# A change to a kernel

A Trainium2 kernel in raw Bass for eight cores. Each change is traced through the code before it is run; then its result is given, and at the end why.

## The inputs

From the reference program:

~~~python
kernel_name = 'mk_seq_preln_d1_jaxref_2048_1afed4'
def setup_inputs(seed: int = 0):
    np.random.seed(seed)
    _w = jnp.asarray
    def _L0_attn_setup():
        import jax, jax.numpy as jnp
        import numpy as np
        HEADS = 16
        key = jax.random.key(seed)
        ks = jax.random.split(key, 5)
        B, T, D = (2, 2048, 2048)
        s = 0.02
        return {'x': jax.random.normal(ks[0], (B, T, D), dtype=jnp.float32), 'Wq': jax.random.normal(ks[1], (D, D), dtype=jnp.float32) * s, 'Wk': jax.random.normal(ks[2], (D, D), dtype=jnp.float32) * s, 'Wv': jax.random.normal(ks[3], (D, D), dtype=jnp.float32) * s, 'Wo': jax.random.normal(ks[4], (D, D), dtype=jnp.float32) * s}
    _L0_attn_in = _L0_attn_setup()
    def _L0_ffn_setup():
        import jax, jax.numpy as jnp
        import numpy as np
        NORM_EPS = 1e-05
        def _quant_input(x):
            s = 127.0 / jnp.clip(jnp.max(jnp.abs(x), axis=-1, keepdims=True), 1e-05, None)
            return jnp.clip(jnp.round(x * s), -128.0, 127.0) / s
        def _rmsnorm(x, w, eps):
            return x * jax.lax.rsqrt(jnp.mean(x * x, axis=-1, keepdims=True) + eps) * w
        key = jax.random.key(seed)
        k0, k1, k2 = jax.random.split(key, 3)
        dim, hidden = (2048, 5632)
        x = jax.random.normal(k0, (4, 2048, dim), dtype=jnp.float32)
        w13 = jax.random.normal(k1, (2 * hidden, dim), dtype=jnp.float32) * 0.02
        w2 = jax.random.normal(k2, (dim, hidden), dtype=jnp.float32) * 0.02
        norm_w = jnp.ones((hidden,), dtype=jnp.float32)
        return {'x': x, 'w13': w13, 'w2': w2, 'norm_w': norm_w}
    _L0_ffn_in = _L0_ffn_setup()
    _d = {
        "L0_attn_x": _L0_attn_in["x"],
        "L0_attn_Wq": _L0_attn_in["Wq"],
        "L0_attn_Wk": _L0_attn_in["Wk"],
        "L0_attn_Wv": _L0_attn_in["Wv"],
        "L0_attn_Wo": _L0_attn_in["Wo"],
        "L0_ffn_w13": _L0_ffn_in["w13"],
        "L0_ffn_w2": _L0_ffn_in["w2"],
        "L0_ffn_norm_w": _L0_ffn_in["norm_w"],
    }
    _x0 = _d["L0_attn_x"]
    _d["L0_attn_x"] = jax.random.normal(jax.random.fold_in(jax.random.key(seed), 1), (4, 2048, 2048), dtype=_x0.dtype)
    del _x0
    return _d
~~~

## The kernel

This version passes the check below. Parts that the changes do not touch are left out, as marked.

~~~python
import contextlib
import numpy as np
import concourse.bass as bass
import concourse.mybir as mybir
from concourse.alu_op_type import AluOpType
from concourse.bass_utils import run_bass_kernel_spmd
F32 = mybir.dt.float32
BF16 = mybir.dt.bfloat16
AF = mybir.ActivationFunctionType
AX = mybir.AxisListType
ADD = AluOpType.add
SUB = AluOpType.subtract
MUL = AluOpType.mult
MAXOP = AluOpType.max
EPS = 1e-5
MAGIC = 12582912.0
RSCALE = 1.0 / 32.0
T, D, H, F = 2048, 2048, 16, 5632
TQ = T // 2
NB = T // 128
NQB = TQ // 128
DC = D // 128
FB = F // 128
NP = FB // 11
ISC = 1.0 / float(np.sqrt(T))
KIB = 1024
BASE = 16512
STEPS = []
# ... lines 29 to 32 left out
NS = len(STEPS)
FIRST = [k for k in range(NS) if STEPS[k][1] == STEPS[k][0] * 128]
PRE = []
for _b in range(NB):
    PRE.append([("V", 0, _b)])
    if _b % 4 == 3:
        PRE[_b].append(("K", 0, _b // 4))
        if _b // 4 < 2:
            PRE[_b].append(("Q", 0, _b // 4))
MAIN = []
for _h in range(H):
    m = []
    if _h < H - 1:
        m += [("K", _h + 1, 0), ("K", _h + 1, 2), ("Q", _h + 1, 0),
              ("Q", _h + 1, 1), ("K", _h + 1, 1), ("K", _h + 1, 3)]
        if _h % 4 == 0:
            m.insert(1, ("S", _h // 4, 0))
        g = _h // 4
        if g < 3 and _h % 4 < 3:
            lo, hi = ((0, 6), (6, 11), (11, 16))[_h % 4]
            m += [("V", g + 1, b) for b in range(lo, hi)]
    else:
        m += [("O", 0, 0), ("O", 1, 0)]
    MAIN.append(m)
UNITS = {"V": 16, "K": 16, "Q": 16, "S": 14, "O": 15}
TILES = [x for seg in PRE for x in seg] + [x for m in MAIN for x in m]
INDEX = {x: n for n, x in enumerate(TILES)}
def last_index(kind, a):
    return max(n for x, n in INDEX.items() if x[0] == kind and x[1] == a)
def fill_counts(h):
    total = sum(UNITS[x[0]] for x in MAIN[h])
    return [(k + 1) * total // NS - k * total // NS for k in range(NS)]
def tiles_done(h, k):
    upto = sum(fill_counts(h)[:k + 1])
    before = upto - fill_counts(h)[k]
    out, at = [], 0
    for x in MAIN[h]:
        at += UNITS[x[0]]
        if before < at <= upto:
            out.append(x)
    return out
FT = [(0, 0), (1, 0), (0, 1), (1, 1)]
# ... lines 75 to 77 left out
NT = len(FT)
LAST_OF_HALF = [max(t for t in range(NT) if FT[t][1] == hf) for hf in range(2)]
LAST_OF_FB = [max(t for t in range(NT) if FT[t][0] == fb) for fb in range(FB)]
def build_program():
    nc = bass.Bass("TRN2", target_bir_lowering=False)
    xt_d = nc.dram_tensor("xt", [T, D], F32, kind="ExternalInput").ap()
    wqk_d = nc.dram_tensor("wqk", [H, 128, 2 * D], F32, kind="ExternalInput").ap()
    wv_d = nc.dram_tensor("wv", [4, 128, DC * 512], F32, kind="ExternalInput").ap()
    wo_d = nc.dram_tensor("wo", [4, 128, DC * 512], F32, kind="ExternalInput").ap()
    w13_d = nc.dram_tensor("w13", [FB, 128, 2 * D], F32, kind="ExternalInput").ap()
    w2_d = nc.dram_tensor("w2", [4, 128, FB * 512], F32, kind="ExternalInput").ap()
    nw_d = nc.dram_tensor("nw", [128, FB], F32, kind="ExternalInput").ap()
    id_d = nc.dram_tensor("ident", [128, 128], F32, kind="ExternalInput").ap()
    mask_d = nc.dram_tensor("masks", [128, 256], F32, kind="ExternalInput").ap()
    out_d = nc.dram_tensor("out", [TQ, D], F32, kind="ExternalOutput").ap()
    x1sp_d = nc.dram_tensor("x1sp", [TQ, D], F32, kind="ExternalOutput").ap()
    def place(name, offset, cols, dtype):
        return nc.alloc_sbuf_tensor_at(name, [128, cols], dtype, offset=BASE + offset)
# ... lines 96 to 98 left out
    onesb = place("onesb", 1792, 128, BF16)
# ... lines 100 to 127 left out
    att = place("att", 68 * KIB, H * TQ, BF16)
    vt = [place("vt0", 100 * KIB, NB * 512, BF16), place("vt1", 132 * KIB, NB * 512, BF16)]
    wv = place("wv_sb", 116 * KIB, DC * 512, BF16)
    wqk = [place(f"wqk{i}", (148 + 8 * i) * KIB, 2 * D, BF16) for i in range(2)]
    qf = [place(f"qf{i}", (164 + 2 * i) * KIB, TQ, BF16) for i in range(2)]
    kf = [place(f"kf{i}", (168 + 4 * i) * KIB, T, BF16) for i in range(2)]
    pvu = [place(f"pvu{i}", (176 + 2 * i) * KIB, 512, F32) for i in range(2)]
    zs = [place(f"zs{i}", (180 + 2 * i) * KIB, 512, F32) for i in range(2)]
    rz = [place(f"rz{i}", (184 + 2 * i) * KIB, 512, F32) for i in range(2)]
    eb = [place(f"eb{i}", (188 + 2 * i) * KIB, 1024, BF16) for i in range(3)]
    xin = [place(f"xin{i}", (68 + 8 * i) * KIB, D, F32) for i in range(3)]
    xhat = [place(f"xhat{i}", (92 + 4 * i) * KIB, D, BF16) for i in range(2)]
    wo = [place("wo0", 100 * KIB, DC * 512, BF16), place("wo1", 116 * KIB, DC * 512, BF16),
          place("wo2", 36 * KIB, DC * 512, BF16), place("wo3", 52 * KIB, DC * 512, BF16)]
# ... lines 142 to 160 left out
    PS = es.enter_context(nc.psum_tensor("PS", [128, 4096], F32))
    PSb = PS[:].bitcast(BF16)
    sem = lambda name: es.enter_context(nc.semaphore(name))
    def bank(b, w=512):
        return PS[:, b * 512: b * 512 + w]
# ... lines 166 to 171 left out
    d_wqk = [sem(f"d_wqk{i}") for i in range(2)]
    d_wo = [sem(f"d_wo{i}") for i in range(4)]
# ... lines 174 to 176 left out
    d_w2 = [sem(f"d_w2{i}") for i in range(8)]
    d_x1r = [sem(f"d_x1r{i}") for i in range(8)]
    d_out = [sem(f"d_out{i}") for i in range(8)]
    g_acc = sem("g_acc")
    a_sd = sem("a_sd")
    a_xh = sem("a_xh")
    a_pj = sem("a_pj")
    a_exp = sem("a_exp")
# ... lines 185 to 192 left out
    v_rs = sem("v_rs")
    v_ev = sem("v_ev")
    v_mask = sem("v_mask")
    v_pvu = sem("v_pvu")
    v_att = sem("v_att")
    v_wo = sem("v_wo")
    v_st2 = sem("v_st2")
# ... lines 200 to 212 left out
    p_pj = sem("p_pj")
    p_s = sem("p_s")
    p_pv = sem("p_pv")
    p_wo = sem("p_wo")
# ... lines 217 to 222 left out
    NPASS = 4
    AHEAD, FIRST_RUN, LAST_RUN = 10, 4, 11
    def out_tile(idx):
        p, b = divmod(idx, 8)
        return 2 * (p // 2) + b // 4, (p % 2) * 4 + b % 4
    def pass_order(p):
        if p == 0:
            order = [(f, b) for f in range(AHEAD) for b in range(4)]
            order += [(f, b) for f in range(AHEAD) for b in (4, 5)]
            order += [(f, b) for f in range(AHEAD) for b in (6, 7)]
        else:
            order = [(f, b) for b in range(8) for f in range(FIRST_RUN)]
        order += [(f, b) for f in range(AHEAD if p == 0 else FIRST_RUN, FB - LAST_RUN)
                  for b in range(8)]
        return order + [(f, b) for b in range(8) for f in range(FB - LAST_RUN, FB)]
    blk = es.enter_context(nc.Block())
    @blk.sync
    def sync_program(sy):
# ... lines 241 to 243 left out
        for b in range(1, NB):
            if b >= 3:
                sy.wait_ge(a_xh, b - 2)
            if b == 4:
                sy.dma_start(identf[:], id_d[:]).then_inc(d_const, 16)
                sy.dma_start(masks[:], mask_d[:]).then_inc(d_const, 16)
                sy.dma_start(nw[:], nw_d[:]).then_inc(d_const, 16)
            sy.dma_start(xin[b % 3][:], xt_d[b * 128:(b + 1) * 128, :]).then_inc(d_x[b % 3], 16)
        sy.wait_ge(p_pj, max(last_index("K", H - 1), last_index("Q", H - 1)) + 1)
        for tc in range(2):
            sy.dma_start(x1s[tc][:], xt_d[tc * 128:(tc + 1) * 128, :]).then_inc(d_xr[tc], 16)
        sy.wait_ge(p_s, H * NS)
        sy.dma_start(x1s[2][:], xt_d[256:384, :]).then_inc(d_xr[2], 16)
        for tc in range(NQB):
            sy.wait_ge(v_wo, 4 * tc + 4)
# ... lines 259 to 284 left out
    def gpsimd_program(g):
        g.dma_start(identb[:], id_d[:]).then_inc(d_constb, 16)
        for q in range(4):
            g.dma_start(wv[:, q * 2048:(q + 1) * 2048],
                        wv_d[0][:, q * 2048:(q + 1) * 2048]).then_inc(d_wv0[q], 16)
        g.dma_start(wqk[0][:], wqk_d[0]).then_inc(d_wqk[0], 16)
        g.wait_ge(p_pj, 8)
        g.dma_start(wqk[1][:], wqk_d[1]).then_inc(d_wqk[1], 16)
        g.wait_ge(p_pj, last_index("V", 0) + 1)
        g.dma_start(wv[:], wv_d[1]).then_inc(d_wv, 16)
        for h in range(2, H):
            g.wait_ge(p_pj, max(last_index("K", h - 2), last_index("Q", h - 2)) + 1)
            g.dma_start(wqk[h % 2][:], wqk_d[h]).then_inc(d_wqk[h % 2], 16)
            if h in (4, 8):
                g.wait_ge(p_pj, last_index("V", h // 4) + 1)
                g.dma_start(wv[:], wv_d[h // 4 + 1]).then_inc(d_wv, 16)
            if h == 12:
                g.wait_ge(p_pj, last_index("V", 3) + 1)
                g.dma_start(wo[1][:], wo_d[1]).then_inc(d_wo[1], 16)
            if h == 13:
                g.wait_ge(p_pv, 12 * NS)
                g.dma_start(wo[0][:], wo_d[0]).then_inc(d_wo[0], 16)
        g.wait_ge(p_pj, max(last_index("K", H - 1), last_index("Q", H - 1)) + 1)
        g.dma_start(wo[2][:], wo_d[2]).then_inc(d_wo[2], 16)
        g.dma_start(wo[3][:], wo_d[3]).then_inc(d_wo[3], 16)
        g.wait_ge(p_pv, H * NS)
        g.dma_start(slab[0][:], w13_d[0]).then_inc(d_w13[0], 16)
        g.wait_ge(v_att, 2 * H)
        g.dma_start(slab[1][:], w13_d[1]).then_inc(d_w13[1], 16)
        g.wait_ge(p_t2, 2 * NQB)
        g.dma_start(slab[2][:], w13_d[2]).then_inc(d_w13[2], 16)
        g.dma_start(slab[3][:], w13_d[3]).then_inc(d_w13[3], 16)
        def load_w2(q, el, k):
            g.dma_start(w2s[4 * el + k][:], w2_d[2 * q + el][:, k * 5632:(k + 1) * 5632]
                        ).then_inc(d_w2[4 * el + k], 16)
# ... lines 320 to 355 left out
    def tensor_program(t):
        def project(n):
            kind, a, b = TILES[n]
            pb = n % 2
            if n >= 2:
                t.wait_ge(a_pj, n - 1)
            if kind == "V":
                if a > 0:
                    t.wait_ge(d_wv, 16 * a)
                else:
                    t.wait_ge(v_ev, 2 * b + 2)
                for c in range(DC):
                    if a == 0 and c % 4 == 0:
                        t.wait_ge(d_wv0[c // 4], 16)
                    ins = t.matmul(bank(pb), lnx[:, c * T + b * 128:c * T + b * 128 + 128],
                                   wv[:, c * 512:c * 512 + 512], start=(c == 0), stop=(c == DC - 1))
                    if c == DC - 1:
                        ins.then_inc(p_pj, 1)
                    yield
            elif kind in ("K", "Q"):
                t.wait_ge(d_wqk[a % 2], 16 * (a // 2 + 1))
                if a == 0:
                    t.wait_ge(v_ev, 8 * b + 8)
                w0 = D if kind == "K" else 0
                for c in range(DC):
                    ins = t.matmul(bank(pb), wqk[a % 2][:, w0 + c * 128:w0 + c * 128 + 128],
                                   lnx[:, c * T + b * 512:c * T + b * 512 + 512],
                                   start=(c == 0), stop=(c == DC - 1))
                    if c == DC - 1:
                        ins.then_inc(p_pj, 1)
                    yield
            elif kind == "S":
                t.wait_ge(a_pj, last_index("V", a) + 1)
                k = 0
                for hh in range(4):
                    for i in range(1, NQB):
                        for blkno in (i, NQB + i):
                            ins = t.matmul(PS[:, pb * 512 + hh * 8:pb * 512 + hh * 8 + 8],
                                           vt[a % 2][:, blkno * 512 + hh * 128:blkno * 512 + hh * 128 + 128],
                                           ind[:, i * 8:i * 8 + 8],
                                           start=(k == 0), stop=(k == 55), skip_group_check=True)
                            k += 1
                            if k == 56:
                                ins.then_inc(p_pj, 1)
                            if k % 4 == 0:
                                yield
            else:
                t.wait_ge(d_wo[a], 16)
                t.wait_ge(v_att, 2 * (H - 2) + 1)
                for c in range(DC - 1):
                    t.matmul(bank(pb), att[:, c * TQ:c * TQ + 128],
                             wo[a][:, c * 512:c * 512 + 512], start=(c == 0), stop=False)
                    yield
        def transposes1(b):
            t.wait_ge(a_xh, b + 1)
            if b >= 2:
                t.wait_ge(v_ev, 2 * b - 2)
            for half in range(2):
                bo = (4 + 2 * (b % 2) + half) * 1024
                for i in range(8):
                    c = half * 8 + i
                    ins = t.transpose(PSb[:, bo + i * 128:bo + i * 128 + 128],
                                      xhat[b % 2][:, c * 128:c * 128 + 128], identb[:])
                ins.then_inc(p_t, 1)
# ... lines 420 to 428 left out
                    pass
                n += 1
        def fill_stream(first):
            for m in range(first, len(TILES)):
                yield from project(m)
        stream = fill_stream(n)
        for h in range(H):
            hh, vb = h % 4, vt[(h // 4) % 2]
            for k, (i, lo, hi) in enumerate(STEPS):
                K = h * NS + k
                w = hi - lo
                half = lo // 512
                if k == 0:
                    t.wait_ge(a_pj, max(last_index("K", h), last_index("Q", h)) + 1)
                    if h % 4 == 0:
                        t.wait_ge(a_pj, last_index("V", h // 4) + 1)
                t.wait_ge(a_exp, K)
                t.matmul(bank(2, w), kf[h % 2][:, i * 128:i * 128 + 128],
                         qf[h % 2][:, lo:hi], start=True, stop=True)
                t.matmul(bank(3, w), kf[h % 2][:, TQ + i * 128:TQ + i * 128 + 128],
                         qf[h % 2][:, lo:hi], start=True, stop=True).then_inc(p_s, 1)
                for _ in range(fill_counts(h)[k]):
                    next(stream)
                t.wait_ge(a_exp, K + 1)
                if i == 0 and h >= 1:
                    t.wait_ge(v_pvu, 2 * h - 1 + half)
                o0 = lo - half * 512
                last = (i == (3 if half == 0 else 7))
                e = eb[K % 3]
                for x in range(2):
                    t.matmul(PS[:, (4 + half) * 512 + o0:(4 + half) * 512 + o0 + w],
                             vb[:, (x * NQB + i) * 512 + hh * 128:(x * NQB + i) * 512 + hh * 128 + 128],
                             e[:, x * 512:x * 512 + w], start=(i == 0 and x == 0), stop=(last and x == 1))
                for x in range(2):
                    ins = t.matmul(PS[:, (6 + half) * 512 + o0:(6 + half) * 512 + o0 + w],
                                   onesb[:], e[:, x * 512:x * 512 + w],
                                   start=(i == 0 and x == 0), stop=(last and x == 1))
                ins.then_inc(p_pv, 1)
        def transposes2(tc):
            t.wait_ge(v_xqr, tc + 1)
            if tc >= 2:
                t.wait_ge(v_xq, 2 * tc - 2)
            else:
                t.wait_ge(v_pvu, 2 * H)
            for half in range(2):
                bo = (4 + 2 * (tc % 2) + half) * 1024
                for i in range(8):
                    c = half * 8 + i
                    ins = t.transpose(PSb[:, bo + i * 128:bo + i * 128 + 128],
                                      xq[tc % 2][:, c * 128:c * 128 + 128], identb[:])
                ins.then_inc(p_t2, 1)
        for tc in range(NQB):
            for e in range(4):
                n = tc * 4 + e
                t.wait_ge(d_wo[e], 16)
                if n in (2, 3):
                    t.wait_ge(a_exp, H * NS)
                if n >= 4:
                    t.wait_ge(v_wo, n - 3)
                for c in range(DC - 1 if n < 2 else 0, DC):
                    if c == DC - 1:
                        t.wait_ge(v_att, 2 * H - 1 if tc < 4 else 2 * H)
                    elif c == 0:
                        t.wait_ge(v_att, 2 * H - 3 if tc < 4 else 2 * H - 2)
                    ins = t.matmul(bank(n % 4), att[:, c * TQ + tc * 128:c * TQ + tc * 128 + 128],
                                   wo[e][:, c * 512:c * 512 + 512], start=(c == 0), stop=(c == DC - 1))
                ins.then_inc(p_wo, 1)
            if 1 <= tc < NQB - 1:
                transposes2(tc - 1)
        def stats_transposes(hf, b0):
            t.wait_ge(v_mx, LAST_OF_HALF[hf] + 1)
            for j in range(4):
                t.transpose(PS[:, b0 * 512 + j * 128:b0 * 512 + j * 128 + 128],
                            mxacc[:, hf * 512 + j * 128:hf * 512 + j * 128 + 128], identf[:])
            t.wait_ge(g_acc, LAST_OF_HALF[hf] + 1)
            for j in range(4):
                ins = t.transpose(PS[:, (b0 + 1) * 512 + j * 128:(b0 + 1) * 512 + j * 128 + 128],
                                  sqacc[:, hf * 512 + j * 128:hf * 512 + j * 128 + 128], identf[:])
            ins.then_inc(p_st, 1)
        def broadcast(hf, b0):
            t.wait_ge(v_dg, hf + 1)
            t.matmul(bank(b0), onesf[:], dg[:], start=True, stop=True).then_inc(p_bc, 1)
# ... lines 511 to 571 left out
    def scalar_program(s):
        def evacuate(x):
            kind, a, b = x
            n = INDEX[x]
            pb = n % 2
            s.wait_ge(p_pj, n + 1)
            if kind == "V":
                s.activation(vt[a % 2][:, b * 512:b * 512 + 512], bank(pb), AF.Copy).then_inc(a_pj, 1)
            elif kind == "K":
                s.activation(kf[a % 2][:, b * 512:b * 512 + 512], bank(pb), AF.Copy).then_inc(a_pj, 1)
            elif kind == "Q":
                s.activation(qf[a % 2][:, b * 512:b * 512 + 512], bank(pb), AF.Copy).then_inc(a_pj, 1)
            else:
                if a >= 2:
                    s.wait_ge(v_pvu, 8 * (a - 1))
                s.activation(vsuf[a % 2][:], bank(pb, 32), AF.Copy).then_inc(a_pj, 1)
# ... lines 588 to 601 left out
        for h in range(H):
            for k, (i, lo, hi) in enumerate(STEPS):
                K = h * NS + k
                w = hi - lo
                s.wait_ge(p_s, K + 1)
                if k in FIRST:
                    s.wait_ge(v_mask, h * NQB + i + 1)
                if K >= 3:
                    s.wait_ge(p_pv, K - 2)
                src = PS[:, 1024:2048].rearrange("p (x w) -> p x w", x=2)[:, :, 0:w]
                dst = eb[K % 3][:].rearrange("p (x w) -> p x w", x=2)[:, :, 0:w]
                s.activation(dst, src, AF.Exp, scale=ISC).then_inc(a_exp, 1)
                if h < H - 1:
                    for x in tiles_done(h, k):
                        evacuate(x)
        for tc in range(NQB):
            s.wait_ge(v_st2, tc + 1)
# ... lines 619 to 626 left out
        def square(ti):
            fb, hf = FT[ti]
            s.wait_ge(v_g, ti + 1)
            if ti >= 2:
                s.wait_ge(g_acc, ti - 1)
                s.wait_ge(v_mx, ti - 1)
            s.activation(sq[ti % 2][:], arena[:, fb * TQ + hf * 512:fb * TQ + hf * 512 + 512],
                         AF.Square).then_inc(a_sq, 1)
# ... lines 635 to 650 left out
    def vector_program(v):
# ... lines 652 to 663 left out
        def evac_t1(b):
            for half in range(2):
                v.wait_ge(p_t, 2 * b + half + 1)
                bo = (4 + 2 * (b % 2) + half) * 1024
                v.tensor_copy(lnx3[:, half * 8:half * 8 + 8, b * 128:b * 128 + 128],
                              PSb[:, bo:bo + 1024].rearrange("p (c w) -> p c w", w=128)).then_inc(v_ev, 1)
        def moments(x, i, landed):
            for e in range(4):
                landed(e)
                v.bn_stats(bst[i][:, 6 * e:6 * e + 6], x[:, e * 512:e * 512 + 512])
            v.drain()
            return v.bn_aggr(mv[i], bst[i][:])
        def shift_scale(i):
            v.reciprocal(rstd[i], sd[i])
            v.drain()
            return v.scalar_tensor_tensor(nmr[i], mv[i][:, 0:1], -1.0, rstd[i], op0=MUL, op1=MUL)
# ... lines 680 to 691 left out
        evac_t1(NB - 1)
        v.wait_ge(d_const, 48)
        v.tensor_tensor(nw2[:], nw[:], nw[:], op=MUL)
        def head_sums(h, half):
            g = h // 4
            last = 6 if half == 0 else NS - 1
            v.wait_ge(p_pv, h * NS + last + 1)
            if h % 4 == 0:
                v.wait_ge(a_pj, INDEX[("S", g, 0)] + 1)
            suf = vsuf[g % 2][:, (h % 4) * 8 + half * 4:(h % 4) * 8 + half * 4 + 4]
            v.tensor_tensor(pvu[half][:].rearrange("p (j w) -> p j w", w=128),
                            bank(4 + half).rearrange("p (j w) -> p j w", w=128),
                            suf.unsqueeze(2).to_broadcast([128, 4, 128]), op=ADD)
            v.tensor_tensor(zs[half][:].rearrange("p (j w) -> p j w", w=128),
                            bank(6 + half).rearrange("p (j w) -> p j w", w=128),
                            cnt[:, half * 4:half * 4 + 4].unsqueeze(2).to_broadcast([128, 4, 128]),
                            op=ADD).then_inc(v_pvu, 1)
        def head_recip(half, piece):
            if piece == 0:
                v.drain()
            v.reciprocal(rz[half][:, piece * 256:piece * 256 + 256],
                         zs[half][:, piece * 256:piece * 256 + 256])
        def head_out(h, half):
            v.drain()
            v.tensor_tensor(att[:, h * TQ + half * 512:h * TQ + half * 512 + 512],
                            pvu[half][:], rz[half][:], op=MUL).then_inc(v_att, 1)
        mask3 = masks[:].rearrange("p (x w) -> p x w", x=2)
        for h in range(H):
            for k, (i, lo, hi) in enumerate(STEPS):
                if k not in FIRST:
                    continue
                v.wait_ge(p_s, h * NS + k + 1)
                s3 = PS[:, 1024:2048].rearrange("p (x w) -> p x w", x=2)[:, :, 0:128]
                v.tensor_tensor(s3, s3, mask3, op=MUL).then_inc(v_mask, 1)
                if i == 0 and h >= 1:
                    head_sums(h - 1, 1)
                elif i in (1, 2) and h >= 1:
                    head_recip(1, i - 1)
                elif i == 3 and h >= 1:
                    head_out(h - 1, 1)
                elif i == 4:
                    head_sums(h, 0)
                elif i in (5, 6):
                    head_recip(0, i - 5)
                elif i == 7:
                    head_out(h, 0)
        head_sums(H - 1, 1)
        head_recip(1, 0)
        head_recip(1, 1)
        head_out(H - 1, 1)
        def evac_t2(tc):
            xq3 = xqfm[:].rearrange("p (c w) -> p c w", w=TQ)
            for half in range(2):
                v.wait_ge(p_t2, 2 * tc + half + 1)
                bo = (4 + 2 * (tc % 2) + half) * 1024
                v.tensor_copy(xq3[:, half * 8:half * 8 + 8, tc * 128:tc * 128 + 128],
                              PSb[:, bo:bo + 1024].rearrange("p (c w) -> p c w", w=128)).then_inc(v_xq, 1)
        def row_scale(tc):
            v.wait_ge(a_y, tc + 1)
            v.reduce_max(mx1, yb[:], axis=AX.X, apply_absolute_value=True)
            v.drain()
            v.tensor_scalar(rs1[:, tc:tc + 1], mx1, EPS, 1.0 / 127.0, op0=MAXOP, op1=MUL)
            v.drain()
            v.reciprocal(s1[tc % 2], rs1[:, tc:tc + 1]).then_inc(v_s1, 1)
        def round_row(tc):
            v.wait_ge(a_z, tc + 1)
            if tc >= 2:
                v.wait_ge(p_t2, 2 * tc - 2)
            v.tensor_scalar(xq[tc % 2][:], yb[:], MAGIC, MAGIC, op0=ADD, op1=SUB).then_inc(v_xqr, 1)
        for tc in range(NQB):
            x1 = x1s[tc % 3]
            for e in range(4):
                n = tc * 4 + e
                v.wait_ge(p_wo, n + 1)
                v.wait_ge(d_xr[tc % 3], 16 * (tc // 3 + 1))
                v.tensor_tensor(x1[:, e * 512:e * 512 + 512], bank(n % 4),
                                x1[:, e * 512:e * 512 + 512], op=ADD).then_inc(v_wo, 1)
                if tc >= 1 and e == 0:
                    row_scale(tc - 1)
# ... lines 771 to 786 left out
        def gate(ti):
            fb, hf = FT[ti]
            g0 = arena[:, fb * TQ + hf * 512:fb * TQ + hf * 512 + 512]
            v.wait_ge(a_r, ti + 1)
            v.wait_ge(p_f, 2 * ti + 2)
            v.tensor_tensor(ut[ti % 2][:], bank(2 * (ti % 4) + 1), rt[ti % 2][:], op=MUL).then_inc(v_u, 1)
            if ti >= 1 and ti - 1 != LAST_OF_HALF[0]:
                peak(ti - 1)
            v.wait_ge(v_u, ti + 1)
            v.tensor_tensor(g0, ut[ti % 2][:], rt[ti % 2][:], op=MUL).then_inc(v_g, 1)
        def peak(ti):
            fb, hf = FT[ti]
            acc = mxacc[:, hf * 512:hf * 512 + 512]
            v.wait_ge(a_sq, ti + 1)
            if fb == 0:
                v.tensor_scalar(acc, sq[ti % 2][:], nw2[:, 0:1], None, op0=MUL).then_inc(v_mx, 1)
            else:
                v.wait_ge(v_mx, ti)
                v.scalar_tensor_tensor(acc, sq[ti % 2][:], nw2[:, fb:fb + 1], acc,
                                       op0=MUL, op1=MAXOP).then_inc(v_mx, 1)
# ... lines 807 to 833 left out
        def spread(hf, b0):
            v.wait_ge(p_bc, hf + 1)
            v.tensor_copy(sbc[:, hf * 512:hf * 512 + 512], bank(b0)).then_inc(v_bc, 1)
        nq = [0]
        def quantize(hf, f0, f1):
            for f in range(f0, f1 + 1):
                g0 = lambda x: arena[:, x * TQ + hf * 512:x * TQ + hf * 512 + 512]
                if f < f1:
                    v.scalar_tensor_tensor(zt[(hf * FB + f) % 3][:], g0(f), nw[:, f:f + 1],
                                           sbc[:, hf * 512:hf * 512 + 512], op0=MUL, op1=MUL)
                if f > f0:
                    v.drain()
                    v.tensor_scalar(g0(f - 1), zt[(hf * FB + f - 1) % 3][:], MAGIC, MAGIC,
                                    op0=ADD, op1=SUB).then_inc(v_q, 1)
                    nq[0] += 1
        def result(idx):
            tc = out_tile(idx)[1]
            v.wait_ge(p_o, idx + 1)
            v.wait_ge(d_x1r[idx % 8], 16 * (idx // 8 + 1))
            v.scalar_tensor_tensor(ot[idx % 8][:], bank(idx % 8), rs2[:, tc:tc + 1],
                                   ot[idx % 8][:], op0=MUL, op1=ADD).then_inc(v_o, 1)
# ... lines 855 to 883 left out
_PROG = []
def _get_prog():
    if not _PROG:
        _PROG.append(build_program())
    return _PROG[0]
def make_inputs(x, Wq, Wk, Wv, Wo, w13, w2, norm_w, n_cores=8):
    def rows_to_partitions(w, n):
        c = w.shape[0] // 128
        return np.ascontiguousarray(
            w.reshape(c, 128, w.shape[1] // n, n).transpose(2, 1, 0, 3)
        ).reshape(w.shape[1] // n, 128, c * n)
    wqk = np.ascontiguousarray(np.concatenate(
        [rows_to_partitions(Wq, 128), rows_to_partitions(Wk, 128)], axis=2))
    wv = rows_to_partitions(Wv, 512)
    wo = rows_to_partitions(Wo, 512)
# ... lines 899 to 935 left out
~~~

## The check

Each version is built for the chip and then run in the instruction-level simulator with its race detector on. The run must end, and the outputs must be finite and agree with the reference within bounds. A version can fail by a data race, a semaphore race, a deadlock, NaN or inf, wrong values, a read of memory that it has not written, or a refusal by the build. The simulator fills memory that was never written with NaN and refuses most reads of bytes that still belong to an earlier tile. The race detector takes semaphore waits and drains, with what follows from them, as order. Queue order serves between TensorE's matmuls and transposes, except in the row-tile case below; on another engine it does not order a compute instruction's write after an earlier compute instruction's read, whatever the distance. It also counts as data races, when nothing orders them, two engines on one PSUM bank and 32-partition quadrant, reads included; two matmuls from different row tiles of one tiling mode into one bank and quadrant; and two Pool instructions in which different Q7 cores both read or both write the same 16 partitions, the cores being counted from each operand's start partition. A wait on an engine's compute instruction covers its earlier compute instructions. Most reads of SBUF or PSUM bytes last written under another tensor's name are refused, padding included.

## Change 1, to the kernel above

~~~diff
--- before.py
+++ after.py
@@ -35,33 +35,54 @@
 PRE = []
 for _b in range(NB):
     PRE.append([("V", 0, _b)])
-    if _b % 4 == 3:
-        PRE[_b].append(("K", 0, _b // 4))
-        if _b // 4 < 2:
-            PRE[_b].append(("Q", 0, _b // 4))
+    PRE[_b] += {3: [("K", 0, 0), ("Q", 0, 0)], 7: [("Q", 0, 1)], 11: [("K", 0, 2)]}.get(_b, [])
+UNITS = {"V": 16, "K": 16, "Q": 16, "S": 14, "O": 15, "Z": 2}
+FILL = NS - 1
 MAIN = []
 for _h in range(H):
-    m = []
+    m = [("K", _h, 1), ("K", _h, 3)]
+    if _h % 4 == 0:
+        m.append(("S", _h // 4, 0))
     if _h < H - 1:
-        m += [("K", _h + 1, 0), ("K", _h + 1, 2), ("Q", _h + 1, 0),
-              ("Q", _h + 1, 1), ("K", _h + 1, 1), ("K", _h + 1, 3)]
-        if _h % 4 == 0:
-            m.insert(1, ("S", _h // 4, 0))
-        g = _h // 4
-        if g < 3 and _h % 4 < 3:
-            lo, hi = ((0, 6), (6, 11), (11, 16))[_h % 4]
-            m += [("V", g + 1, b) for b in range(lo, hi)]
+        m += [("K", _h + 1, 0), ("K", _h + 1, 2), ("Q", _h + 1, 0), ("Q", _h + 1, 1)]
+        if _h // 4 < 3:
+            m += [("V", _h // 4 + 1, b) for b in range(4 * (_h % 4), 4 * (_h % 4) + 4)]
     else:
-        m += [("O", 0, 0), ("O", 1, 0)]
+        m.append(("O", 0, 0))
+    total = sum(UNITS[x[0]] for x in m)
+    for step, z in ((8, ("Z", _h, 0)), (2, ("Z", _h - 1, 1))):
+        at = 0
+        while sum(UNITS[x[0]] for x in m[:at]) * FILL < step * total:
+            at += 1
+        if z[1] >= 0:
+            m.insert(at, z)
     MAIN.append(m)
-UNITS = {"V": 16, "K": 16, "Q": 16, "S": 14, "O": 15}
+MAIN[H - 1].append(("Z", H - 1, 1))
 TILES = [x for seg in PRE for x in seg] + [x for m in MAIN for x in m]
 INDEX = {x: n for n, x in enumerate(TILES)}
+CLEARED = {x: 1 + sum(y[0] not in "ZO" for y in TILES[:n]) for n, x in enumerate(TILES)}
+def z_count(x):
+    return 2 * x[1] + x[2] + 1
 def last_index(kind, a):
     return max(n for x, n in INDEX.items() if x[0] == kind and x[1] == a)
+def last_cleared(kind, a):
+    return CLEARED[TILES[last_index(kind, a)]]
+def proj_bank(n):
+    return 7 if n == len(TILES) - 1 else n % 2
+def wo_bank(n):
+    return (n % 4) ^ proj_bank(INDEX[("O", 0, 0)])
 def fill_counts(h):
-    total = sum(UNITS[x[0]] for x in MAIN[h])
-    return [(k + 1) * total // NS - k * total // NS for k in range(NS)]
+    total = sum(UNITS[x[0]] for x in MAIN[h] if x != ("Z", H - 1, 1))
+    if h < H - 1:
+        upto = [k * total // FILL for k in range(FILL + 1)]
+    else:
+        own = 2 * UNITS["K"] + UNITS["Z"]
+        upto = [k * own // 6 for k in range(6)] + [own + k * (total - own) // 5 for k in range(6)]
+    return [upto[k + 1] - upto[k] for k in range(FILL)] + [0]
+def acc_count(K, half):
+    h, k = divmod(K, NS)
+    per = [sum(STEPS[j][1] // 512 == half for j in range(n)) for n in (k, NS)]
+    return h * per[1] + per[0]
 def tiles_done(h, k):
     upto = sum(fill_counts(h)[:k + 1])
     before = upto - fill_counts(h)[k]
@@ -135,6 +156,9 @@
     zs = [place(f"zs{i}", (180 + 2 * i) * KIB, 512, F32) for i in range(2)]
     rz = [place(f"rz{i}", (184 + 2 * i) * KIB, 512, F32) for i in range(2)]
     eb = [place(f"eb{i}", (188 + 2 * i) * KIB, 1024, BF16) for i in range(3)]
+    csum = [place(f"csum{i}", (194 + 2 * i) * KIB, 512, F32) for i in range(2)]
+    zhi = [place(f"zhi{i}", (198 + 2 * i) * KIB, 512, BF16) for i in range(2)]
+    zlo = [place(f"zlo{i}", (199 + 2 * i) * KIB, 512, BF16) for i in range(2)]
     xin = [place(f"xin{i}", (68 + 8 * i) * KIB, D, F32) for i in range(3)]
     xhat = [place(f"xhat{i}", (92 + 4 * i) * KIB, D, BF16) for i in range(2)]
     wo = [place("wo0", 100 * KIB, DC * 512, BF16), place("wo1", 116 * KIB, DC * 512, BF16),
@@ -177,6 +201,9 @@
     d_w2 = [sem(f"d_w2{i}") for i in range(8)]
     d_x1r = [sem(f"d_x1r{i}") for i in range(8)]
     d_out = [sem(f"d_out{i}") for i in range(8)]
+    g_sum = sem("g_sum")
+    g_sumh = sem("g_sumh")
+    g_hl = sem("g_hl")
     g_acc = sem("g_acc")
     a_sd = sem("a_sd")
     a_xh = sem("a_xh")
@@ -193,6 +220,9 @@
     v_rs = sem("v_rs")
     v_ev = sem("v_ev")
     v_mask = sem("v_mask")
+    v_sum = sem("v_sum")
+    v_hl = sem("v_hl")
+    v_z = sem("v_z")
     v_pvu = sem("v_pvu")
     v_att = sem("v_att")
     v_wo = sem("v_wo")
@@ -249,7 +279,7 @@
                 sy.dma_start(masks[:], mask_d[:]).then_inc(d_const, 16)
                 sy.dma_start(nw[:], nw_d[:]).then_inc(d_const, 16)
             sy.dma_start(xin[b % 3][:], xt_d[b * 128:(b + 1) * 128, :]).then_inc(d_x[b % 3], 16)
-        sy.wait_ge(p_pj, max(last_index("K", H - 1), last_index("Q", H - 1)) + 1)
+        sy.wait_ge(p_pj, last_index("K", H - 1) + 1)
         for tc in range(2):
             sy.dma_start(x1s[tc][:], xt_d[tc * 128:(tc + 1) * 128, :]).then_inc(d_xr[tc], 16)
         sy.wait_ge(p_s, H * NS)
@@ -292,9 +322,22 @@
         g.dma_start(wqk[1][:], wqk_d[1]).then_inc(d_wqk[1], 16)
         g.wait_ge(p_pj, last_index("V", 0) + 1)
         g.dma_start(wv[:], wv_d[1]).then_inc(d_wv, 16)
-        for h in range(2, H):
-            g.wait_ge(p_pj, max(last_index("K", h - 2), last_index("Q", h - 2)) + 1)
-            g.dma_start(wqk[h % 2][:], wqk_d[h]).then_inc(d_wqk[h % 2], 16)
+        def column_sums(h, k):
+            i, lo, hi = STEPS[k]
+            K = h * NS + k
+            done = acc_count(K, 0)
+            e = eb[K % 3]
+            a = csum[0][:, lo:hi]
+            g.wait_ge(a_exp, K + 1)
+            if i == 0:
+                g.wait_ge(g_hl, h)
+                g.tensor_tensor(a, e[:, 0:hi - lo], e[:, 512:512 + hi - lo], op=ADD).then_inc(g_sum, 2)
+            else:
+                g.wait_ge(g_sum, 2 * done)
+                g.tensor_tensor(a, a, e[:, 0:hi - lo], op=ADD).then_inc(g_sum, 1)
+                g.wait_ge(g_sum, 2 * done + 1)
+                g.tensor_tensor(a, a, e[:, 512:512 + hi - lo], op=ADD).then_inc(g_sum, 1)
+        for h in range(H):
             if h in (4, 8):
                 g.wait_ge(p_pj, last_index("V", h // 4) + 1)
                 g.dma_start(wv[:], wv_d[h // 4 + 1]).then_inc(d_wv, 16)
@@ -304,10 +347,20 @@
             if h == 13:
                 g.wait_ge(p_pv, 12 * NS)
                 g.dma_start(wo[0][:], wo_d[0]).then_inc(d_wo[0], 16)
-        g.wait_ge(p_pj, max(last_index("K", H - 1), last_index("Q", H - 1)) + 1)
+            for k in (0, 2, 4, 6):
+                column_sums(h, k)
+            if h >= 1:
+                g.wait_ge(p_pj, INDEX[("Z", h - 1, 0)] + 1)
+            g.wait_ge(g_sum, 2 * acc_count(h * NS + NS, 0))
+            g.tensor_copy(zhi[0][:], csum[0][:]).then_inc(g_sumh, 1)
+            g.wait_ge(g_sumh, h + 1)
+            g.tensor_tensor(zlo[0][:], csum[0][:], zhi[0][:], op=SUB).then_inc(g_hl, 1)
+            g.wait_ge(p_pj, last_index("K", h) + 1)
+            if h + 2 < H:
+                g.dma_start(wqk[h % 2][:], wqk_d[h + 2]).then_inc(d_wqk[h % 2], 16)
         g.dma_start(wo[2][:], wo_d[2]).then_inc(d_wo[2], 16)
         g.dma_start(wo[3][:], wo_d[3]).then_inc(d_wo[3], 16)
-        g.wait_ge(p_pv, H * NS)
+        g.wait_ge(p_pj, INDEX[("Z", H - 1, 1)] + 1)
         g.dma_start(slab[0][:], w13_d[0]).then_inc(d_w13[0], 16)
         g.wait_ge(v_att, 2 * H)
         g.dma_start(slab[1][:], w13_d[1]).then_inc(d_w13[1], 16)
@@ -356,9 +409,13 @@
     def tensor_program(t):
         def project(n):
             kind, a, b = TILES[n]
-            pb = n % 2
+            pb = proj_bank(n)
             if n >= 2:
-                t.wait_ge(a_pj, n - 1)
+                x = TILES[n - 2]
+                if x[0] == "Z":
+                    t.wait_ge(v_z, z_count(x))
+                else:
+                    t.wait_ge(a_pj, CLEARED[x])
             if kind == "V":
                 if a > 0:
                     t.wait_ge(d_wv, 16 * a)
@@ -385,7 +442,7 @@
                         ins.then_inc(p_pj, 1)
                     yield
             elif kind == "S":
-                t.wait_ge(a_pj, last_index("V", a) + 1)
+                t.wait_ge(a_pj, last_cleared("V", a))
                 k = 0
                 for hh in range(4):
                     for i in range(1, NQB):
@@ -399,13 +456,28 @@
                                 ins.then_inc(p_pj, 1)
                             if k % 4 == 0:
                                 yield
+            elif kind == "Z":
+                sums(a, b, bank(pb))
+                yield
+                yield
             else:
                 t.wait_ge(d_wo[a], 16)
-                t.wait_ge(v_att, 2 * (H - 2) + 1)
+                t.wait_ge(v_att, 2 * (H - 2))
                 for c in range(DC - 1):
-                    t.matmul(bank(pb), att[:, c * TQ:c * TQ + 128],
-                             wo[a][:, c * 512:c * 512 + 512], start=(c == 0), stop=False)
+                    if c == DC - 2:
+                        t.wait_ge(v_att, 2 * (H - 2) + 1)
+                    ins = t.matmul(bank(pb), att[:, c * TQ:c * TQ + 128],
+                                   wo[a][:, c * 512:c * 512 + 512], start=(c == 0), stop=False)
+                    if c == DC - 2:
+                        ins.then_inc(p_pj, 1)
                     yield
+        def sums(h, half, out):
+            if half == 0:
+                t.wait_ge(g_hl, h + 1)
+            else:
+                t.wait_ge(v_hl, h + 1)
+            t.matmul(out, onesb[:], zhi[half][:], start=True, stop=False)
+            t.matmul(out, onesb[:], zlo[half][:], start=False, stop=True).then_inc(p_pj, 1)
         def transposes1(b):
             t.wait_ge(a_xh, b + 1)
             if b >= 2:
@@ -429,26 +501,39 @@
                     pass
                 n += 1
         def fill_stream(first):
-            for m in range(first, len(TILES)):
+            for m in range(first, len(TILES) - 1):
                 yield from project(m)
         stream = fill_stream(n)
+        def scores(h, k):
+            i, lo, hi = STEPS[k]
+            K = h * NS + k
+            w = hi - lo
+            if k == 0:
+                t.wait_ge(a_pj, max(CLEARED[("K", h, 0)], CLEARED[("K", h, 2)], CLEARED[("Q", h, 0)]))
+            elif k == 1:
+                t.wait_ge(a_pj, CLEARED[("Q", h, 1)])
+            elif k == FIRST[4]:
+                t.wait_ge(a_pj, last_cleared("K", h))
+            if K >= 2:
+                t.wait_ge(a_exp, K - 1)
+            b0 = 2 + 4 * (K % 2)
+            t.matmul(bank(b0, w), kf[h % 2][:, i * 128:i * 128 + 128],
+                     qf[h % 2][:, lo:hi], start=True, stop=True)
+            t.matmul(bank(b0 + 1, w), kf[h % 2][:, TQ + i * 128:TQ + i * 128 + 128],
+                     qf[h % 2][:, lo:hi], start=True, stop=True).then_inc(p_s, 1)
+        scores(0, 0)
         for h in range(H):
             hh, vb = h % 4, vt[(h // 4) % 2]
             for k, (i, lo, hi) in enumerate(STEPS):
                 K = h * NS + k
                 w = hi - lo
                 half = lo // 512
-                if k == 0:
-                    t.wait_ge(a_pj, max(last_index("K", h), last_index("Q", h)) + 1)
-                    if h % 4 == 0:
-                        t.wait_ge(a_pj, last_index("V", h // 4) + 1)
-                t.wait_ge(a_exp, K)
-                t.matmul(bank(2, w), kf[h % 2][:, i * 128:i * 128 + 128],
-                         qf[h % 2][:, lo:hi], start=True, stop=True)
-                t.matmul(bank(3, w), kf[h % 2][:, TQ + i * 128:TQ + i * 128 + 128],
-                         qf[h % 2][:, lo:hi], start=True, stop=True).then_inc(p_s, 1)
+                if K + 1 < H * NS:
+                    scores((K + 1) // NS, (K + 1) % NS)
                 for _ in range(fill_counts(h)[k]):
                     next(stream)
+                if k == 0 and h % 4 == 0:
+                    t.wait_ge(a_pj, last_cleared("V", h // 4))
                 t.wait_ge(a_exp, K + 1)
                 if i == 0 and h >= 1:
                     t.wait_ge(v_pvu, 2 * h - 1 + half)
@@ -456,13 +541,10 @@
                 last = (i == (3 if half == 0 else 7))
                 e = eb[K % 3]
                 for x in range(2):
-                    t.matmul(PS[:, (4 + half) * 512 + o0:(4 + half) * 512 + o0 + w],
-                             vb[:, (x * NQB + i) * 512 + hh * 128:(x * NQB + i) * 512 + hh * 128 + 128],
-                             e[:, x * 512:x * 512 + w], start=(i == 0 and x == 0), stop=(last and x == 1))
-                for x in range(2):
-                    ins = t.matmul(PS[:, (6 + half) * 512 + o0:(6 + half) * 512 + o0 + w],
-                                   onesb[:], e[:, x * 512:x * 512 + w],
-                                   start=(i == 0 and x == 0), stop=(last and x == 1))
+                    ins = t.matmul(PS[:, (4 + half) * 512 + o0:(4 + half) * 512 + o0 + w],
+                                   vb[:, (x * NQB + i) * 512 + hh * 128:(x * NQB + i) * 512 + hh * 128 + 128],
+                                   e[:, x * 512:x * 512 + w], start=(i == 0 and x == 0),
+                                   stop=(last and x == 1))
                 ins.then_inc(p_pv, 1)
         def transposes2(tc):
             t.wait_ge(v_xqr, tc + 1)
@@ -477,22 +559,28 @@
                     ins = t.transpose(PSb[:, bo + i * 128:bo + i * 128 + 128],
                                       xq[tc % 2][:, c * 128:c * 128 + 128], identb[:])
                 ins.then_inc(p_t2, 1)
+        def output(n, c0, c1):
+            tc, e = divmod(n, 4)
+            t.wait_ge(d_wo[e], 16)
+            if n >= 4 and c0 == 0:
+                t.wait_ge(v_wo, n - 3)
+            for c in range(c0, c1):
+                if c == DC - 1:
+                    t.wait_ge(v_att, 2 * H - 1 if tc < 4 else 2 * H)
+                elif c == 0:
+                    t.wait_ge(v_att, 2 * H - 3 if tc < 4 else 2 * H - 2)
+                ins = t.matmul(bank(wo_bank(n)), att[:, c * TQ + tc * 128:c * TQ + tc * 128 + 128],
+                               wo[e][:, c * 512:c * 512 + 512], start=(c == 0), stop=(c == DC - 1))
+            if c1 == DC:
+                ins.then_inc(p_wo, 1)
+        t.wait_ge(v_z, 2 * H - 1)
+        output(1, 0, DC - 1)
+        sums(H - 1, 1, bank(proj_bank(len(TILES) - 1)))
+        output(2, 0, DC - 1)
+        output(3, 0, DC - 1)
         for tc in range(NQB):
             for e in range(4):
-                n = tc * 4 + e
-                t.wait_ge(d_wo[e], 16)
-                if n in (2, 3):
-                    t.wait_ge(a_exp, H * NS)
-                if n >= 4:
-                    t.wait_ge(v_wo, n - 3)
-                for c in range(DC - 1 if n < 2 else 0, DC):
-                    if c == DC - 1:
-                        t.wait_ge(v_att, 2 * H - 1 if tc < 4 else 2 * H)
-                    elif c == 0:
-                        t.wait_ge(v_att, 2 * H - 3 if tc < 4 else 2 * H - 2)
-                    ins = t.matmul(bank(n % 4), att[:, c * TQ + tc * 128:c * TQ + tc * 128 + 128],
-                                   wo[e][:, c * 512:c * 512 + 512], start=(c == 0), stop=(c == DC - 1))
-                ins.then_inc(p_wo, 1)
+                output(4 * tc + e, DC - 1 if tc == 0 else 0, DC)
             if 1 <= tc < NQB - 1:
                 transposes2(tc - 1)
         def stats_transposes(hf, b0):
@@ -573,7 +661,7 @@
         def evacuate(x):
             kind, a, b = x
             n = INDEX[x]
-            pb = n % 2
+            pb = proj_bank(n)
             s.wait_ge(p_pj, n + 1)
             if kind == "V":
                 s.activation(vt[a % 2][:, b * 512:b * 512 + 512], bank(pb), AF.Copy).then_inc(a_pj, 1)
@@ -608,11 +696,14 @@
                     s.wait_ge(v_mask, h * NQB + i + 1)
                 if K >= 3:
                     s.wait_ge(p_pv, K - 2)
-                src = PS[:, 1024:2048].rearrange("p (x w) -> p x w", x=2)[:, :, 0:w]
+                    s.wait_ge(g_sum, 2 * acc_count(K - 2, 0))
+                    s.wait_ge(v_sum, acc_count(K - 2, 1))
+                b0 = 2 + 4 * (K % 2)
+                src = PS[:, b0 * 512:b0 * 512 + 1024].rearrange("p (x w) -> p x w", x=2)[:, :, 0:w]
                 dst = eb[K % 3][:].rearrange("p (x w) -> p x w", x=2)[:, :, 0:w]
                 s.activation(dst, src, AF.Exp, scale=ISC).then_inc(a_exp, 1)
-                if h < H - 1:
-                    for x in tiles_done(h, k):
+                for x in tiles_done(h, k):
+                    if x[0] not in "ZO":
                         evacuate(x)
         for tc in range(NQB):
             s.wait_ge(v_st2, tc + 1)
@@ -692,23 +783,44 @@
         evac_t1(NB - 1)
         v.wait_ge(d_const, 48)
         v.tensor_tensor(nw2[:], nw[:], nw[:], op=MUL)
-        def head_sums(h, half):
+        def column_sums(h, k):
+            i, lo, hi = STEPS[k]
+            K = h * NS + k
+            e = eb[K % 3]
+            a = csum[1][:, lo - 512:hi - 512]
+            v.wait_ge(a_exp, K + 1)
+            v.drain()
+            if i == 0:
+                v.tensor_tensor(a, e[:, 0:hi - lo], e[:, 512:512 + hi - lo], op=ADD).then_inc(v_sum, 1)
+            else:
+                v.tensor_tensor(a, a, e[:, 0:hi - lo], op=ADD)
+                v.drain()
+                v.tensor_tensor(a, a, e[:, 512:512 + hi - lo], op=ADD).then_inc(v_sum, 1)
+        def high_low(h):
+            if h >= 1:
+                v.wait_ge(p_pj, INDEX[("Z", h - 1, 1)] + 1)
+            v.drain()
+            v.tensor_copy(zhi[1][:], csum[1][:])
+            v.drain()
+            v.tensor_tensor(zlo[1][:], csum[1][:], zhi[1][:], op=SUB).then_inc(v_hl, 1)
+        def head_pv(h, half):
             g = h // 4
-            last = 6 if half == 0 else NS - 1
-            v.wait_ge(p_pv, h * NS + last + 1)
+            v.wait_ge(p_pv, h * NS + (7 if half == 0 else NS))
             if h % 4 == 0:
-                v.wait_ge(a_pj, INDEX[("S", g, 0)] + 1)
+                v.wait_ge(a_pj, CLEARED[("S", g, 0)])
             suf = vsuf[g % 2][:, (h % 4) * 8 + half * 4:(h % 4) * 8 + half * 4 + 4]
             v.tensor_tensor(pvu[half][:].rearrange("p (j w) -> p j w", w=128),
                             bank(4 + half).rearrange("p (j w) -> p j w", w=128),
-                            suf.unsqueeze(2).to_broadcast([128, 4, 128]), op=ADD)
+                            suf.unsqueeze(2).to_broadcast([128, 4, 128]), op=ADD).then_inc(v_pvu, 1)
+        def head_z(h, half):
+            n = INDEX[("Z", h, half)]
+            v.wait_ge(p_pj, n + 1)
             v.tensor_tensor(zs[half][:].rearrange("p (j w) -> p j w", w=128),
-                            bank(6 + half).rearrange("p (j w) -> p j w", w=128),
+                            bank(proj_bank(n)).rearrange("p (j w) -> p j w", w=128),
                             cnt[:, half * 4:half * 4 + 4].unsqueeze(2).to_broadcast([128, 4, 128]),
-                            op=ADD).then_inc(v_pvu, 1)
+                            op=ADD).then_inc(v_z, 1)
         def head_recip(half, piece):
-            if piece == 0:
-                v.drain()
+            v.drain()
             v.reciprocal(rz[half][:, piece * 256:piece * 256 + 256],
                          zs[half][:, piece * 256:piece * 256 + 256])
         def head_out(h, half):
@@ -716,26 +828,43 @@
             v.tensor_tensor(att[:, h * TQ + half * 512:h * TQ + half * 512 + 512],
                             pvu[half][:], rz[half][:], op=MUL).then_inc(v_att, 1)
         mask3 = masks[:].rearrange("p (x w) -> p x w", x=2)
+        def mask(K):
+            if K % NS not in FIRST:
+                return
+            v.wait_ge(p_s, K + 1)
+            b0 = 2 + 4 * (K % 2)
+            s3 = PS[:, b0 * 512:b0 * 512 + 1024].rearrange("p (x w) -> p x w", x=2)[:, :, 0:128]
+            v.tensor_tensor(s3, s3, mask3, op=MUL).then_inc(v_mask, 1)
+        mask(0)
         for h in range(H):
             for k, (i, lo, hi) in enumerate(STEPS):
-                if k not in FIRST:
-                    continue
-                v.wait_ge(p_s, h * NS + k + 1)
-                s3 = PS[:, 1024:2048].rearrange("p (x w) -> p x w", x=2)[:, :, 0:128]
-                v.tensor_tensor(s3, s3, mask3, op=MUL).then_inc(v_mask, 1)
-                if i == 0 and h >= 1:
-                    head_sums(h - 1, 1)
-                elif i in (1, 2) and h >= 1:
-                    head_recip(1, i - 1)
-                elif i == 3 and h >= 1:
+                if h * NS + k + 1 < H * NS:
+                    mask(h * NS + k + 1)
+                if lo >= 512:
+                    column_sums(h, k)
+                for x in tiles_done(h, k):
+                    if x[0] == "Z":
+                        head_z(x[1], x[2])
+                if k == 0 and h >= 1:
+                    head_pv(h - 1, 1)
+                    head_recip(0, 0)
+                elif k == 2 and h >= 1:
+                    head_recip(0, 1)
+                    head_out(h - 1, 0)
+                elif k == 4 and h >= 1:
+                    head_recip(1, 0)
+                elif k == 6 and h >= 1:
+                    head_recip(1, 1)
                     head_out(h - 1, 1)
-                elif i == 4:
-                    head_sums(h, 0)
-                elif i in (5, 6):
-                    head_recip(0, i - 5)
-                elif i == 7:
-                    head_out(h, 0)
-        head_sums(H - 1, 1)
+                elif k == 7:
+                    head_pv(h, 0)
+                elif k == 11:
+                    high_low(h)
+        head_recip(0, 0)
+        head_recip(0, 1)
+        head_out(H - 1, 0)
+        head_pv(H - 1, 1)
+        head_z(H - 1, 1)
         head_recip(1, 0)
         head_recip(1, 1)
         head_out(H - 1, 1)
@@ -764,7 +893,7 @@
                 n = tc * 4 + e
                 v.wait_ge(p_wo, n + 1)
                 v.wait_ge(d_xr[tc % 3], 16 * (tc // 3 + 1))
-                v.tensor_tensor(x1[:, e * 512:e * 512 + 512], bank(n % 4),
+                v.tensor_tensor(x1[:, e * 512:e * 512 + 512], bank(wo_bank(n)),
                                 x1[:, e * 512:e * 512 + 512], op=ADD).then_inc(v_wo, 1)
                 if tc >= 1 and e == 0:
                     row_scale(tc - 1)
~~~

### Trace

1. Inventory, in diff order.
- PRE/MAIN/TILES: K(0,1) and K(0,3) move to MAIN; a new kind Z (2 units) is inserted. CLEARED, proj_bank, wo_bank, a new fill_counts and acc_count are added.
- SBUF: csum (194–198 KiB), zhi and zlo (198–202 KiB). Semaphores: g_sum, g_sumh, g_hl, v_sum, v_hl, v_z.
- SP: the x1s gate becomes K(15) only.
- Pool: column sums of half 0, a high/low split, wqk loads at the end of each head, and a new slab[0] gate.
- PE: clearing waits, Z tiles through `sums`, scores one step ahead on banks 2,3 / 6,7, no per-step ones matmuls, and outputs 1–3 begun early.
- ACT: g_sum/v_sum waits, alternating score banks, evacuation in the last head.
- DVE: column sums of half 1, head_pv/head_z split, mask one step ahead, a new tail.

2. Geometry. The definition of STEPS is left out. The old `last = 6 if half == 0` and the final `i == 3/7` fit (0,0,512),(0,512,1024),…, then i=4..7 in half 1 alone: NS=12, FIRST=[0,2,4,6,8,9,10,11]. Pool's `for k in (0, 2, 4, 6)` is exactly half 0, and FIRST[4]=8.

3. Does the stream run dry or disagree with the counts?
- Head 0: units 174, Z(0,0) inserted once the sum reaches 142, total 176, so 16 per step for k=0..10. Ends are K1 16, K3 32, S 46, …, V1 142, Z 144, V2 160, V3 176. Z is done at k=8.
- Head 1: total 164, Z(0,1) ends at 34 (k=2), Z(1,0) at 132 (k=8).
- Head 12: Z(11,1) at k=3, Z(12,0) at k=9. Head 13: k=3 and k=9.
- Head 15: K1, Z(14,1), K3, O, Z(15,0) = 51; upto 0,5,11,17,22,28,34,37,40,44,47,51. K3 is done at k=5; O and Z(15,0) at k=10. Z(15,1) stays outside, and `range(first, len(TILES) - 1)` matches that.
Yields per tile equal UNITS (S 14, O 15, Z 2), so `next` never exhausts the stream.

4. p_pj and a_pj. Every tile now raises p_pj once, O included (`if c == DC - 2: ins.then_inc(p_pj, 1)`), so n+1 stays right. a_pj skips Z and O, and CLEARED skips the same kinds. The bank guard looks at tile n-2: a Z there waits `v_z, z_count(x)`, where head_z order (h,0),(h,1),(h+1,0) gives 2h+half+1. No later stream tile has O as n-2, so CLEARED of O is never waited on.

5. Scores running ahead. scores(K) waits `a_exp, K - 1`, so exp K-2, which read the same pair, is over, and that exp waited for its mask. K=1 writes banks 6,7, last used by transposes1(15): is their reader done? V(0,15) waited `v_ev, 2 * b + 2` = 32 earlier on PE; closed. Operands: k=0 needs K0, K2, Q0; k=1 needs Q1; k=8 needs K1 and K3. kf columns i*128 and TQ+i*128 with i<4 lie in chunks 0 and 2, so those waits are exact. Evacuating K(h+1) into kf[(h+1)%2] follows ACT's p_s wait inside head h, after all scores of h-1.

6. eb reuse by exp K (three slots). PE readers: p_pv K-2. Pool: 2*acc_count(K-2,0) counts steps up to K-3. DVE: acc_count(K-2,1). For K=12, K-2=10 gives 4 half-0 steps (g_sum 8) and 6 half-1 steps (v_sum 6), step 9 included. Closed.

7. Pool sums. Head 0: i=0 raises g_sum to 2; k=2 waits 2, then 3, reaching 4; after k=6 it is 8. zhi waits 8; zlo waits g_sumh 1. In the next head i=0 waits `g_hl, h`, so both readers of csum[0] are over. zhi[0] waits for p_pj of Z(h-1,0), and zlo comes after it. The first write of csum[0] covers columns 0–512, so nothing unwritten is read. All operands are SBUF starting at partition 0, legal for Pool, with the same core for the same partitions. The +2 increment is on a compute instruction; the Trainium skill's overview states compute semaphores go by 1, while the printed API takes a count. No printed line refuses 2, and the waits are consistent with it. It remains a small risk.

8. DVE hazards. Queue order does not cover a write after a read here, so drains matter.
- csum[1]: column_sums drains first and between its two adds; high_low drains before each op, and waits for p_pj of Z(h-1,1) before overwriting zhi[1].
- pvu[0]: read by head_out at k=2, rewritten at k=7; column_sums at k=3 and k=5 drain between.
- zs[1]: written at k=2 or 3, read by head_recip at k=4, which now drains at every piece. zs[0]: written at k=8–10, read at the next head's k=0 and 2.
- rz is written after a drain and read after head_out's drain.

9. Can engines wait in a circle?
- DVE at step K waits p_s K+2; PE issues scores(K+1) at the start of step K, before its fills. That needs a_exp K only.
- Z(h,0) on PE needs g_hl, hence exp of k=6, which needs no fill at or after step 8.
- Z(h-1,1) needs v_hl = h from DVE step (h-1,11), which needs p_s of (h,0), issued by PE in its own step 11.
- PE at (h,1) waits v_pvu 2h; DVE supplies it at k=0 after p_pv h*NS.
- Pool's wqk load at the end of head h waits K(h,3), then feeds K(h+2,0) in MAIN[h+1]; Pool's head-h work needs nothing from MAIN[h+1].
No cycle appears.

10. The tail.
- O waits v_att 28, then 29 for head 14 half 0, given at DVE (15,2).
- output(1) shares Z(15,0)'s bank and waits `v_z, 2 * H - 1` = 31 = z_count(15,0).
- Outputs 2 and 3 use banks 2,3 after PE waited a_exp 192. Z(15,1) uses bank 7, whose last score user K=191 is covered by that same wait.
- transposes2(1) rewrites banks 6,7: v_pvu no longer covers head_z(15,1), but v_xqr 2 comes from a later DVE instruction, so it does.
- wo_bank permutes banks 0–3 identically on PE and DVE.

11. Aliases. wo[2], wo[3] and x1s wait for K(15,3), the last reader of lnx and wqk. slab[0] waits for Z(15,1)'s p_pj, which implies v_hl 16, all PV on PE's in-order queue, and g_hl 16 through Z(15,0); eb, csum, zhi and zlo are all past use. The placements of slab, x1s and constants, and ACT's PRE evacuation loop, are left out. The new buffers end at 16512 B + 202 KiB, about 218.1 KiB, under 224 KiB.

12. Values. The ones matmul summed eb over keys and partitions; csum sums keys in fp32, and zhi+zlo restores it to roughly 16 bits before the ones matmul. cnt is still added once. head_pv and head_z reproduce the old sums.

13. Forecast: no fault is met. The riskiest new access is the bank-6/7 sharing between running-ahead scores, exp and the last Z, closed by `t.wait_ge(a_exp, K - 1)` and the final a_exp 192. What remains is the +2 increment and unseen placements; the version is expected to pass.

Verdict before the run: it passes the check (chance of passing: 83 in 100).

### Result

The version passed the check. It also gave the right result on a Trainium2 chip.

## Why change 1 passed

A near version deadlocked:

~~~text
DeadlockException: Deadlock detected!
simulate(): machine quiescent with 5 timeline(s) still parked — deadlock:
  Core 0: DVE waits for PE, PE waits for DVE.
  Core 0: DVE is stuck at I-14302 (EventSemaphore, just before kernel.py:835): p_s (Sem194) is 23 and must be >= 24. PE I-2422 (Matmult, kernel.py:520) would add 1, but comes 8 instructions after I-2414, where PE is stuck; 168 more instructions would add to it.
  Core 0: PE is stuck at I-2414 (EventSemaphore, just before kernel.py:427): v_z (Sem175) is 2 and must be >= 3. DVE I-14310 (TensorTensor, kernel.py:816) would add 1, but comes 8 instructions after I-14302, where DVE is stuck; 29 more instructions would add to it.
[cut]
~~~

From that version to this one:

~~~diff
--- before.py
+++ after.py
@@ -467,6 +467,8 @@
                     if c == DC - 2:
                         t.wait_ge(v_att, 2 * (H - 2) + 1)
-                    t.matmul(bank(pb), att[:, c * TQ:c * TQ + 128],
-                             wo[a][:, c * 512:c * 512 + 512], start=(c == 0), stop=False)
+                    ins = t.matmul(bank(pb), att[:, c * TQ:c * TQ + 128],
+                                   wo[a][:, c * 512:c * 512 + 512], start=(c == 0), stop=False)
+                    if c == DC - 2:
+                        ins.then_inc(p_pj, 1)
                     yield
         def sums(h, half, out):
@@ -841,11 +843,14 @@
                 if lo >= 512:
                     column_sums(h, k)
+                for x in tiles_done(h, k):
+                    if x[0] == "Z":
+                        head_z(x[1], x[2])
                 if k == 0 and h >= 1:
                     head_pv(h - 1, 1)
+                    head_recip(0, 0)
                 elif k == 2 and h >= 1:
                     head_recip(0, 1)
                     head_out(h - 1, 0)
                 elif k == 4 and h >= 1:
-                    head_z(h - 1, 1)
                     head_recip(1, 0)
                 elif k == 6 and h >= 1:
@@ -854,9 +859,7 @@
                 elif k == 7:
                     head_pv(h, 0)
-                elif k == 10:
-                    head_z(h, 0)
-                    head_recip(0, 0)
                 elif k == 11:
                     high_low(h)
+        head_recip(0, 0)
         head_recip(0, 1)
         head_out(H - 1, 0)
~~~

The easiest place to break was the loop between PE's bank guard and DVE. In head 1 the stream ends are Z(1,0) 132, V(1,6) 148 and V(1,7) 164, with `upto` 119, 134, 149, 164. So Z(1,0) ends in step 8, and one unit of V(1,7) falls into step 9. V(1,7) has Z(1,0) as tile n-2, so PE waits `t.wait_ge(v_z, z_count(x))` = 3 there, having issued scores only up to step 10 (p_s 23).

The near version ran `head_z(h, 0)` at `k == 10`, after `mask(h * NS + k + 1)`, which is mask(23) waiting p_s 24. PE would raise that in step 10, behind its v_z wait. The message prints those values: p_s 23 of 24, v_z 2 of 3.

In the passing version `for x in tiles_done(h, k)` reads Z(1,0) out in DVE's step 8, before mask(23). It uses the same `fill_counts` that place the tile on PE. DVE's step-8 mask needs only scores of step 9, which PE issues before its step-8 fills. Head 0 escapes the old placement: its V(1,3) starts at unit 160, in step 10, after scores of step 11. The rule comes from the code and the message: two engines must not each keep the increment that the other awaits behind a wait of its own.

The trace in hindsight. Step 3's counts and step 4's "a Z there waits" hold the decisive pieces, but step 9 never joined them: it did not weigh DVE's `tiles_done` placement against PE's v_z guard, the loop on which the near version hung. False: step 9, "needs a_exp K only": scores also wait a_pj at k = 0, 1 and 8. Those waits close: the tiles awaited at k = 0 and 1 belong to the head before (in head 0, to PRE), whose fills end at step 10, and K(h,1) and K(h,3) end by step 5 even in head 15. Step 2 rested on left-out STEPS; the message's 23 and 24 fit NS = 12. The pass settles the unseen placements and step 7's +2 increment for the simulator, and the chip run gave the right result.

To carry over. When a bank's reader on another engine is placed by a fixed step while its writer moves with a fill schedule, check for each head that the reader comes before any wait on scores which the writer's engine issues behind its bank guard.
